# A change to a kernel

A Trainium2 kernel in raw Bass for eight cores. Each change is traced through the code before it is run; then its result is given, and at the end why.

## The inputs

The reference program's inputs, by name, type and shape, before any split over the cores:

~~~text
x: float32 [8, 256, 128]
ctx_1024: float32 [8, 256, 128]
g_xattn: float32 [4]
g_ffn: float32 [4]
L0_xattn_igate_kernel: float32 [384, 4]
L0_xattn_igate_bias: float32 [4]
L0_xattn_fgate_kernel: float32 [384, 4]
L0_xattn_fgate_bias: float32 [4]
L0_xattn_rms_scale: float32 [32]
L0_ffn_router_w: float32 [128, 8]
L0_ffn_w1: float32 [8, 128, 512]
L0_ffn_b1: float32 [8, 512]
L0_ffn_w2: float32 [8, 512, 128]
L0_ffn_b2: float32 [8, 128]
L0_ffn_gamma: float32 [8, 128]
L0_ffn_beta: float32 [8, 128]
L1_xattn_Wq: float32 [128, 128]
L1_xattn_Wk: float32 [128, 128]
L1_xattn_Wv: float32 [128, 128]
L1_ffn_router_w: float32 [32, 128]
L1_ffn_router_bias: float32 [32]
L1_ffn_gate_w: float32 [32, 128, 128]
L1_ffn_up_w: float32 [32, 128, 128]
L1_ffn_down_w: float32 [32, 128, 128]
L1_ffn_sgate_w: float32 [512, 128]
L1_ffn_sup_w: float32 [512, 128]
L1_ffn_sdown_w: float32 [128, 512]
L2_xattn_Wq: float32 [128, 128]
L2_xattn_Wkv: float32 [16, 128]
L2_xattn_Wc: float32 [128, 128]
L2_ffn_q_w: float32 [128, 128]
L2_ffn_q_b: float32 [128]
L2_ffn_k_w: float32 [128, 64]
L2_ffn_k_b: float32 [64]
L2_ffn_v_w: float32 [128, 64]
L2_ffn_v_b: float32 [64]
L2_ffn_o_w: float32 [128, 128]
L2_ffn_o_b: float32 [128]
L2_ffn_router_w: float32 [128, 8]
L2_ffn_router_b: float32 [8]
L2_ffn_w1: float32 [8, 128, 256]
L2_ffn_b1: float32 [8, 256]
L2_ffn_w2: float32 [8, 256, 128]
L2_ffn_b2: float32 [8, 128]
L3_xattn_Wq: float32 [128, 128]
L3_xattn_bq: float32 [128]
L3_xattn_Wk: float32 [128, 128]
L3_xattn_bk: float32 [128]
L3_xattn_Wv: float32 [128, 128]
L3_xattn_bv: float32 [128]
L3_ffn_gate_w: float32 [8, 128]
L3_ffn_lb_bias: float32 [8]
L3_ffn_w1: float32 [8, 128, 128]
L3_ffn_w2: float32 [8, 128, 128]
L3_ffn_cfc: float32 [128, 128]
L3_ffn_cproj: float32 [128, 128]
~~~

## The kernel

This version passes the check below. Parts that the changes do not touch are left out, as marked.

~~~python
from contextlib import ExitStack
import numpy as np
import concourse.bass as bass
from concourse import mybir
F32 = mybir.dt.float32
F16 = mybir.dt.float16
BF16 = mybir.dt.bfloat16
U32 = mybir.dt.uint32
ALU = mybir.AluOpType
ACT = mybir.ActivationFunctionType
X_AXIS = mybir.AxisListType.X
CORES = 8
P = 128
N, D = 256, 128
T = N // P
NHEAD = 16
BLK = 32
HG = P // BLK
GROUPS = NHEAD // HG
# ... lines 20 to 22 left out
SHIFT = 1024.0
G_SCALE = 1024.0
W_SCALE = 64.0
# ... lines 26 to 31 stand in the diff
class Steps:
    def __init__(self, sem):
        self.sem, self.n = sem, 0
    def inc(self, ins):
        ins.then_inc(self.sem, 1)
        self.n += 1
    def link(self, eng, ins):
        ins.then_inc(self.sem, 1)
        self.n += 1
# ... lines 41 to 54 stand in the diff
    st.link(dve, nc.vector.reciprocal(k.std[:, :], k.std[:, :]))
    for t in range(T):
        nc.vector.tensor_scalar(k.xn[:, t, :], k.x[:, t, :], k.mv[:, t, 0:1], k.std[:, t:t + 1],
                                ALU.subtract, ALU.mult).then_inc(k.ln_xn, 1)
    for p in prep:
        p.vector(dve)
def ln_std(nc, k, act, i):
    act.wait_ge(k.ln_var, i + 1)
    nc.scalar.activation(k.std[:, :], k.mv[:, :, 1], ACT.Sqrt, bias=k.ln_eps[:, 0:1]).then_inc(k.ln_std, 1)
def warm_up(nc, k, products, bank=5):
# ... lines 65 to 85 left out
class Loads:
# ... lines 87 to 105 left out
    def make_hi(self, nc, act, p, part=0, parts=1):
        _, _, n, at = self.pieces[p]
# ... lines 108 to 112 left out
        ins = nc.scalar.activation(piece, piece, ACT.Copy, scale=W_SCALE)
# ... lines 114 to 116 left out
        _, _, n, at = self.pieces[p]
        pool.wait_ge(self.s_hi, p + 1)
        for part in range(parts):
# ... lines 120 to 125 left out
    def sync(self, nc, sp, attentions):
# ... lines 127 to 145 left out
        sp.wait_ge(k.l0f_downs, 8)
        for name in ("l2f_dn", "l3f_dn"):
            self.whole(nc, sp, name, k.dn[name[:3]], d[name])
# ... lines 149 to 155 stand in the diff
    W3 = N + P
    SCALE = float(1.0 / np.sqrt(HD))
# ... lines 158 to 171 left out
    s_ctp, s_ctx, s_wkv, s_mask, s_g, s_a, s_abs, s_soft, s_top, s_em, s_ntop, s_tp, s_cols, s_v, s_st, s_lg, s_d, s_c, s_o, s_ss, s_rs = [
# ... lines 173 to 179 left out
    def tensor(pe):
# ... lines 181 to 206 left out
        def weigh(r):
            pe.wait_ge(s_c, r + 1)
            c = cT[r % 2]
            nc.tensor.matmul(out[:, 0, r, :], c[:, 0:P], Vm[:, 0, r, :], start=True, stop=True)
            nc.tensor.matmul(out[:, 1, r, :], c[:, P:N], Vm[:, 0, r, :], start=True, stop=False)
            nc.tensor.matmul(out[:, 1, r, :], c[:, N:W3], Vm[:, 1, r, :], start=False, stop=True).then_inc(s_o, 1)
        def turn(i, src):
            for t in range(T):
                at = NH * (2 * i + t)
                ins = nc.tensor.transpose(cols_psum[:, at:at + NH], src[:, t * P:(t + 1) * P], k.ident[0:NH, 0:NH])
            ins.then_inc(s_tp, 1)
# ... lines 218 to 240 left out
        st = k.act_steps
# ... lines 242 to 250 left out
        nc.scalar.activation(soft, e1, ACT.Ln, bias=1.0).then_inc(s_soft, 1)
# ... lines 252 to 277 left out
        st = k.dve_steps
# ... lines 279 to 315 left out
        at = k.attn[:, :, :].rearrange("p t (h e) -> p t h e", h=NH)
# ... lines 317 to 328 left out
class Feed:
    def __init__(self, nc, k, tag, ln, E, K, kind, router, bias=None, guard=None):
        self.nc, self.k, self.tag, self.ln, self.E, self.K, self.kind = nc, k, tag, ln, E, K, kind
        self.router, self.bias, self.guard = router, bias, guard
        self.s_xh, self.s_xl, self.s_logits, self.s_arg, self.s_exp, self.s_G = k.feed_sems
        self.at = ("l0f", "l1f", "l2f", "l3f").index(tag) + 1
        E, K = self.E, self.K
# ... lines 336 to 367 left out
        nc, st, E, K = self.nc, self.k.dve_steps, self.E, self.K
# ... lines 369 to 387 left out
        nc, k, st, E = self.nc, self.k, self.k.dve_steps, self.E
# ... lines 389 to 411 left out
        at = k.up_at[self.tag] + col
# ... lines 413 to 431 left out
    bank = lambda e, b: k.ps[:, b, 0:N]
# ... lines 433 to 469 left out
    def scalar(act):
        f.inputs_scalar(act, prep)
        f.exp_scalar(act)
        for e in range(E):
            if e >= R:
                act.wait_ge(s_dn, e - R + 1)
            for b in range(NF):
                i = e * NF + b
                act.wait_ge(s_up, i + 1)
                nc.scalar.activation(H[e % R][:, b, :], k.ps[:, b, 0:N], ACT.Gelu, bias=b1[:, i:i + 1],
                                     scale=1.0 / W_SCALE).then_inc(s_act, 1)
                if i % 2:
                    L.make_hi(nc, act, 4 + i // 8, i // 2 % 4, 4)
            if e == 2:
                act.wait_ge(s_gtp, 1)
                nc.scalar.activation(gT, k.ps[0:E, 6, 0:N], ACT.Copy).then_inc(s_gT, 1)
        nc.scalar.preload_act_table_set("sqrt_and_others")
# ... lines 487 to 504 left out
        st = k.dve_steps
# ... lines 506 to 546 left out
class Gated:
    LAGS = {"swiglu": (5, 4, 4), "gelu": (3, 2, 1), "relu2": (4, 4, 4)}
    def __init__(self, nc, k, tag, kind, gi, units, shared, feed, b1=None, b2=None, make=(), ln=None, src=None, done=None):
        self.done = done
# ... lines 551 to 558 left out
        self.at = ("l1f", "l2f", "l3f").index(tag) + 1
# ... lines 560 to 639 left out
        for bank, blocks in banks:
# ... lines 641 to 652 left out
    def scalar(self, act):
# ... lines 654 to 656 left out
        for s in self.steps():
            if s < U:
                bank, n = self.banks(s)[0][0], self.cols(s)
# ... lines 660 to 713 left out
        nc, k, st, E = self.nc, self.k, self.k.dve_steps, self.f.E
# ... lines 715 to 718 left out
        nc, k, f, st, U = self.nc, self.k, self.f, self.k.dve_steps, len(self.units)
# ... lines 720 to 749 left out
    def tensor(pe):
        ln_tensor(nc, k, pe, ln, prep)
        g.tensor(pe)
    def scalar(act):
        g.f.inputs_scalar(act, prep)
        g.scalar(act)
    def pool(pool):
        g.pool(pool)
    def vector(dve):
        ln_vector(nc, k, dve, ln, prep)
        g.f.pads_vector(dve)
        g.f.inputs_vector(dve)
        g.vector(dve)
# ... lines 763 to 765 left out
def values_copy(nc, k, a, bank):
    for t in range(T):
        ins = nc.scalar.activation(a.V[:, t, :, 0:a.dv], values_psum(k, a, bank, t), ACT.Copy)
    return ins
class ContextKeys:
    def __init__(self, nc, k, a, part, bank):
        self.nc, self.k, self.a, self.part, self.bank = nc, k, a, part, bank
        self.s_p, self.s_hi, self.s_packed = a.key_sems[:3]
        self.groups = [(g, k.ps[:, bank, c:c + N]) for g, c in ((2 * part, 0), (2 * part + 1, N))] if part < 2 else None
    def tensor(self, pe):
        nc, k, a = self.nc, self.k, self.a
        pe.wait_ge(k.loads.s[a.in_sem], 16)
        if self.groups:
            for g, out in self.groups:
                ins = nc.tensor.matmul(out, a.w["k"][:, g * P:(g + 1) * P], k.ctxT[:, :], start=True, stop=True)
        else:
            for t in range(T):
                out = k.ps[:, self.bank, t * P:(t + 1) * P]
                ins = nc.tensor.matmul(out, k.ctxT[:, t * P:(t + 1) * P], a.w["v"], start=True, stop=a.bias_v is None)
                if a.bias_v is not None:
                    ins = nc.tensor.matmul(out, k.ones[0:1, :], a.bias_v[0:1, :], start=False, stop=True)
        ins.then_inc(self.s_p, 1)
# ... lines 788 to 804 left out
    def vector(self, dve):
        nc, k, a = self.nc, self.k, self.a
        if not self.groups:
            return
        dve.wait_ge(self.s_hi, self.part + 1)
        if a.after is not None:
            dve.wait_ge(a.after.s_place, a.PLACED)
        for g, kk in self.groups:
            hi = k.hi[:, 4 + g % 2, :]
            if a.bias is None:
                ins = nc.vector.scalar_tensor_tensor(a.K[:, g, :], hi, a.sign_k, kk, ALU.mult, ALU.add)
            else:
                ins = nc.vector.scalar_tensor_tensor(a.K[:, g, :], kk, a.bias[:, 4 + g:5 + g], hi, ALU.add, ALU.add)
        ins.then_inc(self.s_packed, 1)
class ContextChoice:
# ... lines 820 to 823 left out
    def tensor(self, pe):
        nc, k, a = self.nc, self.k, self.a
        pe.wait_ge(k.loads.s[a.in_sem], 16)
        for t in range(T):
            nc.tensor.matmul(self.kv[:, t, :], k.ctxT[:, t * P:(t + 1) * P], a.w["kv"], start=True, stop=True)
        nc.tensor.matmul(k.ps[:, self.banks[0], 0:N], a.w["full"], k.ctxT[:, :], start=True, stop=True).then_inc(self.s_p, 1)
    def spread(self, part):
        return self.k.Kc[:, :, :].rearrange("p t (j r) -> p t j r", j=HG)[:, :, :, 2 + 8 * part:10 + 8 * part]
    def keys(self):
        return self.kv[:, :, 0:8].unsqueeze(2).to_broadcast([P, T, HG, 8])
    def scalar(self, act):
        nc, k = self.nc, self.k
        act.wait_ge(k.s_fill, 3)
        act.wait_ge(self.s_p, 1)
        for part in (0, 2):
            nc.scalar.activation(self.spread(part), self.keys(), ACT.Copy)
        nc.scalar.activation(k.Vc[:, :, 0, :], self.kv[:, :, 8:16], ACT.Copy).then_inc(self.s_hi, 1)
        nc.scalar.activation(k.choice[:, :], k.ps[:, self.banks[0], 0:N], ACT.Copy).then_inc(self.s_hi, 1)
    def vector(self, dve):
        nc, k = self.nc, self.k
        dve.wait_ge(self.s_hi, 1)
        nc.vector.tensor_tensor(self.spread(1), self.keys(), self.spread(0), ALU.subtract)
        nc.vector.tensor_tensor(k.Vc[:, :, 1, :], self.kv[:, :, 8:16], k.Vc[:, :, 0, :], ALU.subtract)
        for a in self.biased:
            dve.wait_ge(k.loads.s[a.in_sem], 16)
# ... lines 849 to 857 stand in the diff
        self.w, self.K, self.V, self.in_sem, self.keys, self.bias, self.bias_v = w, K, V, in_sem, keys, bias, bias_v
# ... lines 859 to 868 stand in the diff
            self.key_sems = [k.sem(f"{tag}_keys_{n}") for n in ("projected", "hi", "packed", "placed")]
            self.s_place = self.key_sems[3]
            self.s_places = [self.s_place] * GROUPS
        if self.own:
            self.s_places = {g: k.sem(f"{tag}_keys_placed{g}") for g in self.DMA_PLACES}
# ... lines 874 to 884 stand in the diff
        return slice(BLK * j, BLK * (j + 1))
    def place_keys(self, nc, sp):
        k = self.k
        sp.wait_ge(k.s_fill, 3)
        for g in self.DMA_PLACES if self.own else range(GROUPS):
            if self.own:
                sp.wait_ge(self.s_prep, self.b_prep + g + 1)
            else:
                sp.wait_ge(self.key_sems[2], g // 2 + 1)
            for j in range(HG):
# ... lines 895 to 900 stand in the diff
        return self.k.ps[:, (7, 5, 4, 7)[g], N:2 * N]
    def proj(self, pe, g):
# ... lines 903 to 984 stand in the diff
            self.score_context(pe)
        for g in range(2 if self.keys == "ctx" else 3):
            self.proj(pe, g)
        if self.mqa:
            self.choose(pe)
# ... lines 990 to 1030 stand in the diff
        if self.bias is not None and g == 0:
            act.wait_ge(self.s_sb, 1)
        if self.bias is None:
            ins = nc.scalar.activation(k.hi[:, g, :], self.q_psum(g), ACT.Copy)
        else:
            ins = nc.scalar.activation(k.hi[:, g, :], self.q_psum(g), ACT.Identity, bias=self.signed[:, g:g + 1], scale=self.sign_q)
        if self.own:
            if g >= 2:
# ... lines 1039 to 1074 stand in the diff
        if self.bias is None:
            ins = nc.vector.scalar_tensor_tensor(k.Qs[:, g, :], k.hi[:, g, :], self.sign_q, self.q_psum(g), ALU.mult, ALU.add)
        else:
            ins = nc.vector.scalar_tensor_tensor(k.Qs[:, g, :], self.q_psum(g), self.bias[:, g:g + 1], k.hi[:, g, :], ALU.add, ALU.add)
        if self.own:
            ins = nc.vector.scalar_tensor_tensor(self.K[:, g, :], self.k_psum(g), self.bias[:, 4 + g:5 + g],
# ... lines 1081 to 1147 stand in the diff
            k.sem(f"{tag}_{x}") for x in ("context_scores", "onehot", "onehot_tp", "onehot_T", "selected", "chosen")]
        as_f16 = lambda u: k.P32[:, u, 0:N].bitcast(F16)
        self.oh = as_f16(0).rearrange("p (t m) -> p t m", t=T)
# ... lines 1151 to 1186 left out
        nc, k, st = self.nc, self.k, self.k.dve_steps
# ... lines 1188 to 1202 left out
def attention_stage(nc, k, a, add, prep=(), pieces=(), after=None):
    def tensor(pe):
        ln_tensor(nc, k, pe, a.ln, prep, after)
        a.tensor(pe)
    def scalar(act):
        ln_scalar(nc, k, act, a.ln, prep)
        a.scalar(act)
    def pool(pool):
        if pieces:
# ... lines 1212 to 1282 stand in the diff
    def vector(dve):
        ln_vector(nc, k, dve, a.ln, prep)
        a.vector(dve)
        g.f.pads_vector(dve)
        dve.wait_ge(lat.s_out, 1)
        nc.vector.tensor_tensor(k.xl[:, :], k.xnT[:, :], k.xh[:, :], ALU.subtract).then_inc(g.f.s_xl, 1)
        g.vector(dve)
# ... lines 1290 to 1300 left out
    out, at = {}, 0
# ... lines 1302 to 1305 left out
def program(nc, d, out):
    with ExitStack() as ctx:
        k = Ctx()
        k.d = d
        def sb(name, shape, dt=F32):
            return ctx.enter_context(nc.sbuf_tensor(name, shape, dt))
        k.sem = lambda name: ctx.enter_context(nc.semaphore(name))
        k.x, k.xn, k.ctx, k.attn = [sb(n, [P, T, D]) for n in ("x", "xn", "ctx", "attn")]
        k.xnT, k.ctxT, k.attnT = [sb(n, [P, N]) for n in ("xnT", "ctxT", "attnT")]
        k.xh, k.xl = sb("x_hi", [P, N], F16), sb("x_lo", [P, N], F16)
        k.stats, k.mv, k.std = sb("stats", [P, T, 6]), sb("mv", [P, T, 2]), sb("std", [P, T])
        k.early = sb("early", [P, sum(EARLY.values())])
        k.consts, k.ones = sb("consts", [P, sum(CONSTS.values())]), sb("ones", [1, P])
        k.Qs, k.hi = sb("Qs", [P, GROUPS, N], F16), sb("hi", [P, GROUPS + 2, N], F16)
# ... lines 1320 to 1322 left out
        k.ident, k.g_all, k.gate_w, k.gate_b, k.rms_w, k.mask, k.head_row = [e[n] for n in (
            "ident", "gates", "gate_w", "gate_b", "rms", "mask", "head_row")]
        k.signs, k.shift_rows, k.iota = e["signs"], e["shift"], e["iota"]
        k.gating = sb("gating", [P, 33 * P], F16)
        k.one_hot, k.identh = k.gating[:, 0:32 * P], k.gating[:, 32 * P:33 * P]
# ... lines 1328 to 1334 left out
        k.up_at, k.dn, at = {}, {}, [0, 0]
# ... lines 1336 to 1338 left out
        at = [0, 0]
# ... lines 1340 to 1343 left out
        k.KZ, context_keys = sb("KZ", [P, GROUPS, HG, N], F16), sb("K", [P, GROUPS, N], F16)
        k.Qaug, k.NM = sb("Qaug", [P, 2, N], F16), sb("NM", [P, 2, T, P], F16)
        k.choice, k.Kc, k.Vc = sb("choice", [P, N]), sb("Kc", [P, T, P], F16), sb("Vc", [P, T, 2, 8], F16)
        V8, V1 = sb("V8", [P, T, NHEAD, BLK]), sb("V1", [P, T, 1, BLK])
        k.P32, k.PH, k.PL = sb("P32", [P, 4, 1024]), sb("PH", [P, 4, 1024], F16), sb("PL", [P, 4, 1024], F16)
        own_keys = k.PL[:, 2:3, :].rearrange("p a (g n) -> p (a g) n", g=GROUPS)
        k.shift_zeros = k.NM[:, :, :, :].rearrange("p r t n -> p (r t n)")
        k.PH_f32, k.PL_f32 = [b[:, :, :].rearrange("p a b -> p (a b)").bitcast(F32) for b in (k.PH, k.PL)]
# ... lines 1352 to 1355 left out
        k.misc, k.small, k.idx_i = sb("misc", [P, 480]), sb("small", [P, 128]), sb("idx_i", [P, T * 8], U32)
        k.cmask = k.Qaug[:, :, :].rearrange("p r n -> p (r n)").bitcast(BF16)[:, 0:N + P]
        k.identb, k.tanh_g, k.mhalf = sb("identb", [P, P], BF16), sb("tanh_g", [P, 8]), sb("minus_half", [P, 8])
        k.ln_eps = sb("ln_eps", [P, 1])
        k.ps = ctx.enter_context(nc.psum_tensor("ps", [P, 8, 512], F32))
        k.ln_var, k.ln_std, k.ln_xn, k.ln_tp, k.ln_T = [k.sem("ln_" + n) for n in ("var", "std", "xn", "tp", "T")]
        k.s_fill, k.s_tanh, k.s_eps = [k.sem(n) for n in ("fill", "tanh", "eps")]
        k.l0f_downs, k.s_done, k.s_stored = k.sem("l0f_down"), k.sem("x_done"), k.sem("stored")
        k.dve_steps, k.act_steps = Steps(k.sem("dve_steps")), Steps(k.sem("act_steps"))
# ... lines 1365 to 1378 stand in the diff
        feed = [Feed(nc, k, "l1f", 3, 32, 4, "softmax_all", w["l1x"]["router"], w["l1x"]["router_b"], (ALU.max, 1e-12)),
                Feed(nc, k, "l2f", None, 8, 2, "softmax_all", w["l2m"]["router"], w["l2m"]["router_b"], (ALU.add, 1e-8)),
                Feed(nc, k, "l3f", 7, 8, 2, "sigmoid", w["l3x"]["router"], w["l3x"]["router_b"], (ALU.add, 1e-6))]
        latent = Latent(nc, k, att[2], w["l2m"]["out"], w["l2m"]["out_b"])
        gated = [Gated(nc, k, "l1f", "swiglu", 3, pairs(0, 36), (0, 1), feed[0], ln=3,
                       make=list(zip((4, 6, 8, 10, 12, 13, 14, 15, 16), range(l1 + 4, len(k.loads.pieces))))),
                 Gated(nc, k, "l2f", "gelu", 5, [(e,) for e in range(8)], (), feed[1], b1=w["l2m"]["b1"],
                       b2=w["l2m"]["b2"][0:8, :], src=latent),
                 Gated(nc, k, "l3f", "relu2", 7, [(0,)] + pairs(1, 9), (0,), feed[2], ln=7, done=k.s_done)]
        early = [ContextKeys(nc, k, att[0], part, (1, 2, 0)[part]) for part in range(3)]
        late = [ContextKeys(nc, k, att[3], part, (1, 1, 0)[part]) for part in range(3)]
        stages = [mlstm(nc, k, early[0]), normed_experts(nc, k, 1, early[1:]),
                  attention_stage(nc, k, att[0], 2, [ContextChoice(nc, k, att[1], att[2:], (0, 1))], (6, 7), k.l0f_var),
                  gated_stage(nc, k, 3, gated[0], late[0:1]),
                  projected_attention_stage(nc, k, att[1], 4, w["l2x"]["out"], att[2], late[1:2]),
                  latent_stage(nc, k, latent, gated[1], late[2:3]), attention_stage(nc, k, att[3], 6), gated_stage(nc, k, 7, gated[2])]
        with nc.Block() as block:
            @block.sync
            def _(sp):
                k.loads.sync(nc, sp, att)
                for t in range(T):
                    sp.wait_ge(k.s_done, t + 1)
                    sp.dma_start(out[t * P:(t + 1) * P, :], k.x[:, t, :]).then_inc(k.s_stored, 16)
# ... lines 1402 to 1432 left out
def joined(spec, parts):
    a = np.zeros((P, sum(spec.values())), np.float32)
    at = 0
    for name, width in spec.items():
        part = parts[name]
# ... lines 1438 to 1440 left out
def layouts(i):
# ... lines 1442 to 1465 left out
    o["early"] = joined(EARLY, dict(
        ident=np.eye(P), gates=np.repeat(np.stack([f(i["g_xattn"]), f(i["g_ffn"])], 1).reshape(1, 8), P, 0),
# ... lines 1468 to 1476 left out
    for part in range(2):
# ... lines 1478 to 1497 left out
    o["l2m"] = joined(L2M, dict(
        q=blocks(half(i["L2_ffn_q_w"]), 4), k=blocks(i["L2_ffn_k_w"], 4), v=f(i["L2_ffn_v_w"]),
        bias=bias_cols(half(i["L2_ffn_q_b"]), i["L2_ffn_k_b"], 4), bias_v=f(i["L2_ffn_v_b"]).reshape(1, -1), out=f(i["L2_ffn_o_w"]),
        out_b=f(i["L2_ffn_o_b"]).reshape(P, 1), router=f(i["L2_ffn_router_w"]), router_b=spread(i["L2_ffn_router_b"]),
        b1=hidden_cols(i["L2_ffn_b1"]), b2=f(i["L2_ffn_b2"])))
    o["l3x"] = joined(L3X, dict(
        q=blocks(i["L3_xattn_Wq"], 8), k=blocks(i["L3_xattn_Wk"], 8), v=f(i["L3_xattn_Wv"]),
        bias=bias_cols(i["L3_xattn_bq"], i["L3_xattn_bk"], 8), bias_v=f(i["L3_xattn_bv"]).reshape(1, -1),
# ... lines 1506 to 1522 left out
~~~

## The check

Each version is built for the chip and then run in the instruction-level simulator with its race detector on. The run must end, and the outputs must be finite and agree with the reference within bounds. A version can fail by a data race, a semaphore race, a deadlock, NaN or inf, wrong values, a read of memory that it has not written, or a refusal by the build. The simulator fills memory that was never written with NaN and refuses most reads of bytes that still belong to an earlier tile. The race detector takes semaphore waits and drains, with what follows from them, as order. Queue order serves between TensorE's matmuls and transposes, except in the row-tile case below; on another engine it does not order a compute instruction's write after an earlier compute instruction's read, whatever the distance. It also counts as data races, when nothing orders them, two engines on one PSUM bank and 32-partition quadrant, reads included; two matmuls from different row tiles of one tiling mode into one bank and quadrant; and two Pool instructions in which different Q7 cores both read or both write the same 16 partitions, the cores being counted from each operand's start partition. A wait on an engine's compute instruction covers its earlier compute instructions. Most reads of SBUF or PSUM bytes last written under another tensor's name are refused, padding included.

## Change 1, to the kernel above

~~~diff
--- before.py
+++ after.py
@@ -26,6 +26,7 @@
 WARM = (0, 9, 10, 9, 8, 2, 9, 13)
 WARM_TURNED = (0, 3, 2, 3, 2, 2, 2, 3)
 WARM_OUT = (4, 1)
+SPLIT_LN = (3, 5, 7)
 WARM_UP = 8
 PIECE = 1024
 RING = 4
@@ -41,14 +42,22 @@
         eng.wait_ge(self.sem, self.n)
 class Ctx:
     pass
+def ln_stats(nc, k, dve, t):
+    st = k.dve_steps
+    st.link(dve, nc.vector.bn_stats(k.stats[:, t, :], k.x[:, t, :]))
+    st.link(dve, nc.vector.bn_aggr(k.mv[:, t, :], k.stats[:, t, :]))
 def ln_vector(nc, k, dve, i, prep=()):
     st = k.dve_steps
-    for t in range(T):
-        ins = nc.vector.bn_stats(k.stats[:, t, :], k.x[:, t, :])
-        st.inc(ins)
-    dve.wait_ge(st.sem, st.n)
-    for t in range(T):
-        ins = nc.vector.bn_aggr(k.mv[:, t, :], k.stats[:, t, :])
+    if i in SPLIT_LN:
+        st.link(dve, nc.vector.bn_stats(k.stats[:, 1, :], k.x[:, 1, :]))
+        ins = nc.vector.bn_aggr(k.mv[:, 1, :], k.stats[:, 1, :])
+    else:
+        for t in range(T):
+            ins = nc.vector.bn_stats(k.stats[:, t, :], k.x[:, t, :])
+            st.inc(ins)
+        dve.wait_ge(st.sem, st.n)
+        for t in range(T):
+            ins = nc.vector.bn_aggr(k.mv[:, t, :], k.stats[:, t, :])
     ins.then_inc(k.ln_var, 1)
     dve.wait_ge(k.ln_var, i + 1)
     dve.wait_ge(k.ln_std, i + 1)
@@ -149,7 +158,7 @@
         for p in range(self.first["l2f"], len(self.pieces)):
             self.piece(nc, sp, p)
         attentions[2].place_keys(nc, sp)
-        sp.wait_ge(attentions[2].done, 1)
+        sp.wait_ge(k.attention_sems[-1], T * 3)
         attentions[3].place_keys(nc, sp)
 def mlstm(nc, k, prep):
     NH, HD = 4, 32
@@ -849,9 +858,10 @@
             nc.vector.tensor_scalar(a.signed[:, 0:4], a.bias[:, 0:4], a.sign_q, None, ALU.mult)
             nc.vector.tensor_scalar(a.signed[:, 4:8], a.bias[:, 4:8], a.sign_k, k.shift_rows, ALU.mult, ALU.add).then_inc(a.s_sb, 1)
 class Attention:
-    DMA_PLACES = (1, 2)
+    DMA_PLACES = (1, 2, 3)
     PLACED = 16 * NHEAD
     UNITS = 2 * GROUPS
+    LAG = 2
     def __init__(self, nc, k, n, tag, ln, kd, dv, scale, w, K, V, in_sem, keys, bias=None, bias_v=None, done=None):
         self.done, self.after = done, None
         self.nc, self.k, self.n, self.tag, self.ln, self.kd, self.dv, self.scale = nc, k, n, tag, ln, kd, dv, scale
@@ -859,10 +869,11 @@
         self.own, self.mqa = keys == "own", keys == "chosen"
         self.sign_q, self.sign_k = [k.signs[:, c:c + 1] for c in ((0, 1) if kd == 8 else (2, 3))]
         (self.s_pj, self.s_hi, self.s_prep, self.s_mx, self.s_rd, self.s_nm, self.s_mt, self.s_qa, self.s_st, self.s_ex,
-         self.s_pv, self.s_ot, self.s_otp) = k.attention_sems
-        self.b_pj = self.b_hi = self.b_prep = self.b_nm = self.b_mt = self.b_qa = self.b_pv = self.b_ot = GROUPS * n
+         self.s_pv, self.s_ot, self.s_otp, self.s_at) = k.attention_sems
+        self.b_pj = self.b_hi = self.b_prep = self.b_nm = self.b_mt = self.b_qa = GROUPS * n
         self.b_mx = self.b_rd = NHEAD * n
-        self.b_st = self.b_ex = self.UNITS * n
+        self.b_st = self.b_ex = self.b_pv = self.UNITS * n
+        self.b_ot, self.b_otp, self.b_at = (T + 1) * n, T * n, T * n
         if bias is not None:
             self.s_sb, self.signed = k.sem(f"{tag}_signed_bias"), k.signed[:, 8 * (n % 2):8 * (n % 2) + 8]
         if keys == "ctx":
@@ -874,11 +885,10 @@
             self.s_v, self.s_vc = [k.sem(f"{tag}_values{x}") for x in ("", "_copied")]
         if self.mqa:
             self.select_sems()
-        self.OT = [k.ps[:, 6 + g % 2, 0:N] for g in range(GROUPS)]
-        self.OS = [k.PL_f32[:, g * N:(g + 1) * N] for g in range(GROUPS)]
-        self.O = k.ps[:, 2:4, :].rearrange("p t (h e) -> p t h e", h=NHEAD)
-        self.MT = [k.ps[:, b, N:N + P].bitcast(F16) for b in (6, 6, 7, 6)]
-        self.mx = k.small[:, 0:16].rearrange("p (r t j) -> p r t j", r=2, t=T)
+        self.OS = [k.PL_f32[:, t * 512:(t + 1) * 512] for t in range(T)]
+        self.O = [k.ps[:, b, :].rearrange("p (h e) -> p h e", h=NHEAD) for b in (6, 1)]
+        self.MT = k.ps[:, 2, 0:P].bitcast(F16)
+        self.mx = k.small[:, 0:16].rearrange("p (r h) -> p r h", r=2)
         self.rs = k.small[:, 16:16 + T * NHEAD].rearrange("p (t h) -> p t h", t=T)
         self.attn = k.attn[:, :, 0:NHEAD * dv].rearrange("p t (h e) -> p t h e", h=NHEAD)
     def head(self, j):
@@ -895,6 +905,9 @@
                 sp.dma_start(k.KZ[self.head(j), g, j, :], self.K[self.head(j), g, :]).then_inc(self.s_places[g], 16)
     def group_keys(self, g):
         return 0 if self.mqa else g
+    def out_psum(self, t, g):
+        bank = 6 if t == 0 else 7 if g < GROUPS - 1 else 0
+        return self.k.ps[:, bank, g * P:(g + 1) * P]
     def q_psum(self, g):
         return self.k.ps[:, (7, 5, 4, 7)[g], 0:N]
     def k_psum(self, g):
@@ -903,82 +916,79 @@
         nc, k = self.nc, self.k
         if g == 3:
             pe.wait_ge(self.s_prep, self.b_prep + 1)
-            if self.own:
-                pe.wait_ge(self.s_vc, 1)
         ins = nc.tensor.matmul(self.q_psum(g), self.w["q"][:, g * P:(g + 1) * P], k.xnT[:, :], start=True, stop=True)
         if self.own:
             ins = nc.tensor.matmul(self.k_psum(g), self.w["k"][:, g * P:(g + 1) * P], k.xnT[:, :], start=True, stop=True)
         ins.then_inc(self.s_pj, 1)
     def own_values(self, pe):
         nc, k, nv = self.nc, self.k, NHEAD * self.dv
-        pe.wait_ge(self.s_prep, self.b_prep + 1)
         for t in range(T):
-            out = k.ps[:, 7, t * P:t * P + nv]
+            out = k.ps[:, 6, t * P:t * P + nv]
             nc.tensor.matmul(out, k.xnT[:, t * P:(t + 1) * P], self.w["v"][:, 0:nv], start=True, stop=False)
             ins = nc.tensor.matmul(out, k.ones[0:1, :], self.bias_v[0:1, 0:nv], start=False, stop=True)
         ins.then_inc(self.s_v, 1)
-    def max_scores(self, pe, g, js):
-        nc, k = self.nc, self.k
-        pe.wait_ge(self.s_prep, self.b_prep + g + 1)
-        if self.keys == "ctx" and g == 0 and js[0] == 0:
-            pe.wait_ge(self.s_place, self.PLACED)
-        if self.own and g in self.DMA_PLACES and js[0] == 0:
-            pe.wait_ge(self.s_places[g], 16 * HG)
+    def max_scores(self, pe, i, js):
+        nc, k, t = self.nc, self.k, i // 2
         for j in js:
-            if 4 * g + j >= 2:
-                pe.wait_ge(self.s_rd, self.b_rd + 4 * g + j - 1)
-            for t in range(T):
-                ins = nc.tensor.matmul(k.ps[:, j % 2, t * N:(t + 1) * N], k.Qs[:, g, t * P:(t + 1) * P],
-                                       k.KZ[:, self.group_keys(g), j, :], start=True, stop=True)
+            if t == 0:
+                pe.wait_ge(self.s_prep, self.b_prep + 2 * (i % 2) + j // 2 + 1)
+            if 4 * i + j >= 2:
+                pe.wait_ge(self.s_rd, self.b_rd + 4 * i + j - 1)
+            g = 2 * (i % 2) + j // 2
+            if self.own and t == 0 and g in self.DMA_PLACES and j % 2 == 0:
+                pe.wait_ge(self.s_places[g], 16 * HG)
+            for x in range(2):
+                ins = nc.tensor.matmul(k.ps[:, j % 2, x * N:(x + 1) * N], k.Qs[:, g, t * P:(t + 1) * P],
+                                       k.KZ[:, self.group_keys(g), 2 * (j % 2) + x, :], start=True, stop=True)
             ins.then_inc(self.s_mx, 1)
-    def turn(self, pe, g):
-        nc, k = self.nc, self.k
-        pe.wait_ge(self.s_nm, self.b_nm + g + 1)
-        if g:
-            pe.wait_ge(self.s_qa, self.b_qa + g)
-        if g == 3:
-            pe.wait_ge(self.s_ot, self.b_ot + 1)
-        for t in range(T):
-            ins = nc.tensor.transpose(self.MT[g][:, t * P:(t + 1) * P], k.NM[:, g % 2, t, :], k.identh)
+    def turn(self, pe, i):
+        nc, k = self.nc, self.k
+        pe.wait_ge(self.s_nm, self.b_nm + i + 1)
+        if i:
+            pe.wait_ge(self.s_ex, self.b_ex + 2 * i - 1)
+        for c in range(2):
+            ins = nc.tensor.transpose(self.MT[:, c * P:(c + 1) * P], k.NM[:, i % 2, c, :], k.identh)
         ins.then_inc(self.s_mt, 1)
     def scores_T(self, pe, u):
-        nc, k, g, hc = self.nc, self.k, u // 2, u % 2
-        if hc == 0:
-            pe.wait_ge(self.s_qa, self.b_qa + g + 1)
-        if g:
+        nc, k, i, c = self.nc, self.k, u // 2, u % 2
+        g = self.group_keys(2 * (i % 2) + c)
+        if c == 0:
+            pe.wait_ge(self.s_qa, self.b_qa + i + 1)
+        if i:
             pe.wait_ge(self.s_ex, self.b_ex + u - 1)
-        elif hc == 1:
+        elif c == 1:
             pe.wait_ge(self.s_prep, self.b_prep + 3)
-        for jj in range(2):
-            keys = k.KZ[:, self.group_keys(g), 2 * hc + jj, :]
-            for t in range(T):
-                ins = nc.tensor.matmul(k.ps[:, 2 + 2 * hc + jj, t * N:(t + 1) * N], keys[:, t * P:(t + 1) * P],
-                                       k.Qaug[:, g % 2, :], start=True, stop=True)
-        ins.then_inc(self.s_st, 1)
-    def weigh(self, pe, g):
-        nc, k = self.nc, self.k
-        pe.wait_ge(self.s_ex, self.b_ex + 2 * g + 2)
-        if g >= 2:
-            pe.wait_ge(self.s_ot, self.b_ot + g - 1)
-        at = 2 * (g % 2)
-        probs = k.P32[:, at:at + 2, :].rearrange("p u (j s q) -> p (u j) s q", j=2, s=T)
         for s in range(T):
             for j in range(HG):
-                ins = nc.tensor.matmul(self.OT[g][self.head(j), :], self.V[:, s, 0 if self.mqa else HG * g + j, :], probs[:, j, s, :],
+                out = k.ps[:, 2 + 2 * c + j // 2, (2 * (j % 2) + s) * P:(2 * (j % 2) + s + 1) * P]
+                ins = nc.tensor.matmul(out, k.KZ[:, g, j, s * P:(s + 1) * P], k.Qaug[:, i % 2, c * P:(c + 1) * P], start=True, stop=True)
+        ins.then_inc(self.s_st, 1)
+    def weigh(self, pe, u):
+        nc, k, t, g = self.nc, self.k, u // 4, u % 4
+        if u == 0 and self.own:
+            pe.wait_ge(self.s_vc, 1)
+        pe.wait_ge(self.s_ex, self.b_ex + u + 1)
+        probs = k.P32[:, u % 4, :].rearrange("p (j s q) -> p j s q", j=HG, s=T)
+        for s in range(T):
+            for j in range(HG):
+                ins = nc.tensor.matmul(self.out_psum(t, g)[self.head(j), :], self.V[:, s, 0 if self.mqa else HG * g + j, :], probs[:, j, s, :],
                                        start=(s == 0), stop=(s == T - 1))
         ins.then_inc(self.s_pv, 1)
-    def turn_out(self, pe, g):
-        nc, k = self.nc, self.k
-        pe.wait_ge(self.s_ot, self.b_ot + g + 1)
-        for t in range(T):
-            ins = nc.tensor.transpose(k.ps[:, 2 + t, g * P:(g + 1) * P], self.OS[g][:, t * P:(t + 1) * P], k.ident)
-        if g == GROUPS - 1:
+    def turn_out(self, pe, t, groups):
+        nc, k = self.nc, self.k
+        bank = (6, 1)[t]
+        for g in groups:
+            pe.wait_ge(self.s_ot, self.b_ot + 1 + t + (t == 1 and g == GROUPS - 1))
+            ins = nc.tensor.transpose(k.ps[:, bank, g * P:(g + 1) * P], self.OS[t][:, g * P:(g + 1) * P], k.ident)
+        if groups[-1] == GROUPS - 1:
             ins.then_inc(self.s_otp, 1)
-    def tensor(self, pe):
+    def tensor(self, pe, between=None):
         nc, k = self.nc, self.k
         pe.wait_ge(self.k.loads.s[self.in_sem], 16)
         pe.wait_ge(self.k.loads.s["gating"], 16)
         pe.wait_ge(self.k.ln_T, self.ln + 1)
+        if self.keys == "ctx":
+            pe.wait_ge(self.s_place, self.PLACED)
         if self.own:
             pe.wait_ge(self.k.s_fill, 4)
         if self.mqa:
@@ -990,41 +1000,32 @@
         self.max_scores(pe, 0, (0, 1))
         if self.keys == "ctx":
             self.proj(pe, 2)
+        if self.own:
+            self.proj(pe, 3)
+            self.own_values(pe)
         self.max_scores(pe, 0, (2, 3))
-        if self.own:
-            self.own_values(pe)
-        else:
+        if not self.own:
             self.proj(pe, 3)
-            self.max_scores(pe, 1, (0, 1))
+        self.max_scores(pe, 1, (0, 1))
         for u in range(self.UNITS):
-            g, hc = u // 2, u % 2
-            if hc == 0:
-                self.turn(pe, g)
-                if (1 if self.own else 0) < g < GROUPS - 1:
-                    self.max_scores(pe, g + 1, (2,))
+            i, c = u // 2, u % 2
+            if c == 0:
+                self.turn(pe, i)
+                if 0 < i < GROUPS - 1:
+                    self.max_scores(pe, i + 1, (2,))
             self.scores_T(pe, u)
-            if self.own and u < 4:
-                if u == 1:
-                    self.max_scores(pe, 1, range(HG))
-                    self.proj(pe, 3)
-                if u == 2:
-                    self.max_scores(pe, 2, (0, 1))
-                if u == 3:
-                    self.max_scores(pe, 2, (2, 3))
-                    self.weigh(pe, 0)
-                    self.max_scores(pe, 3, (0, 1))
-                continue
-            if hc == 0 and g + 1 < GROUPS:
-                self.max_scores(pe, g + 1, (3,) if g else (2, 3))
-            if hc == 1 and g >= 1:
-                self.weigh(pe, g - 1)
-            if hc == 1 and g + 2 < GROUPS:
-                self.max_scores(pe, g + 2, (0, 1))
-        pe.wait_ge(self.s_ex, self.b_ex + self.UNITS - 1)
-        for g in range(GROUPS - 1):
-            self.turn_out(pe, g)
-        self.weigh(pe, GROUPS - 1)
-        self.turn_out(pe, GROUPS - 1)
+            if c == 0 and i + 1 < GROUPS:
+                self.max_scores(pe, i + 1, (3,) if i else (2, 3))
+            if u >= self.LAG:
+                self.weigh(pe, u - self.LAG)
+            if c == 1 and i + 2 < GROUPS:
+                self.max_scores(pe, i + 2, (0, 1))
+        self.turn_out(pe, 0, range(GROUPS))
+        self.weigh(pe, self.UNITS - 2)
+        if between is not None:
+            between(pe)
+        self.weigh(pe, self.UNITS - 1)
+        self.turn_out(pe, 1, range(GROUPS))
     def proj_hi(self, act, g):
         nc, k = self.nc, self.k
         act.wait_ge(self.s_pj, self.b_pj + g + 1)
@@ -1039,36 +1040,36 @@
                 act.wait_ge(self.s_prep, self.b_prep + g - 1)
             ins = nc.scalar.activation(k.hi[:, 4 + g % 2, :], self.k_psum(g), ACT.Identity, bias=self.signed[:, 4 + g:5 + g], scale=self.sign_k)
         ins.then_inc(self.s_hi, 1)
-    def scalar(self, act):
+    def scalar(self, act, between=None):
         nc, k = self.nc, self.k
         for g in range(2 if self.keys == "ctx" else 3):
             self.proj_hi(act, g)
         nc.scalar.preload_act_table_set("exp_and_others")
         if self.mqa:
             self.choice_scalar(act)
+        for g in range(2 if self.keys == "ctx" else 3, GROUPS):
+            self.proj_hi(act, g)
         if self.own:
             act.wait_ge(self.s_v, 1)
-            values_copy(nc, k, self, 7).then_inc(self.s_vc, 1)
-        for g in range(2 if self.keys == "ctx" else 3, GROUPS):
-            if not (self.own and g == 3):
-                self.proj_hi(act, g)
+            values_copy(nc, k, self, 6).then_inc(self.s_vc, 1)
         for u in range(self.UNITS):
             act.wait_ge(self.s_st, self.b_st + u + 1)
             if u >= 4:
-                act.wait_ge(self.s_pv, self.b_pv + u // 2 - 1)
-            hc = u % 2
-            s = k.ps[:, 2 + 2 * hc:4 + 2 * hc, :].rearrange("p a b -> p (a b)")
+                act.wait_ge(self.s_pv, self.b_pv + u - 3)
+            c = u % 2
+            s = k.ps[:, 2 + 2 * c:4 + 2 * c, :].rearrange("p a b -> p (a b)")
             nc.scalar.activation(k.P32[:, u % 4, :], s, ACT.Exp, scale=self.scale).then_inc(self.s_ex, 1)
-            if self.own and u == 1:
-                self.proj_hi(act, 3)
-            if u in (3, 5):
-                self.copy_out(act, u // 2 - 1)
-        self.copy_out(act, 2)
-        self.copy_out(act, 3)
+            if u == 5:
+                self.copy_out(act, 0, 0, GROUPS)
+        self.copy_out(act, 1, 0, GROUPS - 1)
+        if between is not None:
+            between(act)
+        self.copy_out(act, 1, GROUPS - 1, GROUPS)
         nc.scalar.preload_act_table_set("sqrt_and_others")
-    def copy_out(self, act, g):
-        act.wait_ge(self.s_pv, self.b_pv + g + 1)
-        self.nc.scalar.activation(self.OS[g], self.OT[g], ACT.Copy).then_inc(self.s_ot, 1)
+    def copy_out(self, act, t, a, b):
+        act.wait_ge(self.s_pv, self.b_pv + GROUPS * t + b)
+        bank = 6 if t == 0 else 7 if a == 0 else 0
+        self.nc.scalar.activation(self.OS[t][:, a * P:b * P], self.k.ps[:, bank, a * P:b * P], ACT.Copy).then_inc(self.s_ot, 1)
     def pack(self, dve, g):
         nc, k = self.nc, self.k
         dve.wait_ge(self.s_hi, self.b_hi + g + 1)
@@ -1081,67 +1082,69 @@
                                                  k.hi[:, 4 + g % 2, :], ALU.add, ALU.add)
             if g not in self.DMA_PLACES:
                 k.dve_steps.link(dve, ins)
-            for j in range(0 if g in self.DMA_PLACES else HG):
-                ins = nc.vector.tensor_copy(k.KZ[self.head(j), g, j, :], self.K[self.head(j), g, :])
+                for j in range(HG):
+                    ins = nc.vector.tensor_copy(k.KZ[self.head(j), g, j, :], self.K[self.head(j), g, :])
         if self.mqa and g == 0:
             for j in range(2, HG):
                 ins = nc.vector.tensor_copy(k.KZ[self.head(j), 0, j, :], self.chosen_keys[self.head(j), :])
         ins.then_inc(self.s_prep, 1)
-    def maxima(self, dve, g, js):
+    def maxima(self, dve, i, js):
         nc, k = self.nc, self.k
         for j in js:
-            dve.wait_ge(self.s_mx, self.b_mx + 4 * g + j + 1)
-            nc.vector.tensor_reduce(self.mx[:, g % 2, :, j], k.ps[:, j % 2, :].rearrange("p (t n) -> p t n", t=T), X_AXIS,
+            dve.wait_ge(self.s_mx, self.b_mx + 4 * i + j + 1)
+            nc.vector.tensor_reduce(self.mx[:, i % 2, 2 * j:2 * j + 2], k.ps[:, j % 2, :].rearrange("p (h n) -> p h n", h=2), X_AXIS,
                                     ALU.max).then_inc(self.s_rd, 1)
-    def shifts(self, dve, g):
+    def shifts(self, dve, i):
         nc, k, st = self.nc, self.k, self.k.dve_steps
-        dve.wait_ge(self.s_rd, self.b_rd + 4 * g + 4)
-        if g >= 2:
-            dve.wait_ge(self.s_mt, self.b_mt + g - 1)
-        nm = k.NM[:, g % 2, :, :].rearrange("p t (j r) -> p t j r", r=BLK)
-        full = k.small[:, 56:64].rearrange("p (t j) -> p t j", t=T)
-        for out in (full, nm[:, :, :, 0]):
-            ins = nc.vector.tensor_scalar(out, self.mx[:, g % 2, :, :], -1.0 / SHIFT, None, ALU.mult)
-        st.link(dve, ins)
-        nc.vector.tensor_tensor(nm[:, :, :, 1], full, nm[:, :, :, 0], ALU.subtract).then_inc(self.s_nm, 1)
-    def shift_q(self, dve, g):
-        nc, k = self.nc, self.k
-        dve.wait_ge(self.s_mt, self.b_mt + g + 1)
-        if g >= 2:
-            dve.wait_ge(self.s_st, self.b_st + 2 * g - 2)
-        nc.vector.tensor_tensor(k.Qaug[:, g % 2, :], self.MT[g], k.Qs[:, g, :], ALU.add).then_inc(self.s_qa, 1)
-    def vector(self, dve):
-        nc, k, st, dv = self.nc, self.k, self.k.dve_steps, self.dv
+        dve.wait_ge(self.s_rd, self.b_rd + 4 * i + 4)
+        if i >= 2:
+            dve.wait_ge(self.s_mt, self.b_mt + i - 1)
+        nm = k.NM[:, i % 2, :, :].rearrange("p g (j r) -> p (g j) r", r=BLK)
+        st.link(dve, nc.vector.tensor_scalar(nm[:, :, 0], self.mx[:, i % 2, :], -1.0 / SHIFT, None, ALU.mult))
+        nc.vector.scalar_tensor_tensor(nm[:, :, 1], self.mx[:, i % 2, :], -1.0 / SHIFT, nm[:, :, 0], ALU.mult,
+                                       ALU.subtract).then_inc(self.s_nm, 1)
+    def shift_q(self, dve, i):
+        nc, k, t = self.nc, self.k, i // 2
+        dve.wait_ge(self.s_mt, self.b_mt + i + 1)
+        if i >= 2:
+            dve.wait_ge(self.s_st, self.b_st + 2 * i - 2)
+        two = lambda v: v.rearrange("p (g q) -> p g q", g=2)
+        nc.vector.tensor_tensor(two(k.Qaug[:, i % 2, :]), two(self.MT), k.Qs[:, 2 * (i % 2):2 * (i % 2) + 2, t * P:(t + 1) * P],
+                                ALU.add).then_inc(self.s_qa, 1)
+    def finish(self, dve, t):
+        nc, st, dv = self.nc, self.k.dve_steps, self.dv
+        dve.wait_ge(self.s_otp, self.b_otp + t + 1)
+        st.link(dve, nc.vector.reciprocal(self.rs[:, t, :], self.O[t][:, :, dv]))
+        nc.vector.tensor_tensor(self.attn[:, t], self.O[t][:, :, 0:dv], self.rs[:, t, :].unsqueeze(2).to_broadcast([P, NHEAD, dv]),
+                                ALU.mult).then_inc(self.s_at, 1)
+        dve.wait_ge(self.s_at, self.b_at + t + 1)
+    def vector(self, dve, between=None):
         if self.mqa:
             self.choice_vector(dve)
         self.pack(dve, 0)
+        self.pack(dve, 1)
         if self.own:
-            self.maxima(dve, 0, (0, 1))
-        self.pack(dve, 1)
-        self.maxima(dve, 0, range(2 if self.own else 0, HG))
-        for g in range(GROUPS):
-            self.shifts(dve, g)
-            if g == 0:
+            self.pack(dve, 2)
+        self.maxima(dve, 0, (0, 1))
+        if self.own:
+            self.pack(dve, 3)
+        self.maxima(dve, 0, (2, 3))
+        for i in range(GROUPS):
+            self.shifts(dve, i)
+            if i == 0 and not self.own:
                 self.pack(dve, 2)
-            elif g + 1 < GROUPS and not (g == 1 and self.own):
-                self.maxima(dve, g + 1, (0,))
-            self.shift_q(dve, g)
-            if g == 0:
-                if not self.own:
-                    self.pack(dve, 3)
+            elif i + 1 < GROUPS:
+                self.maxima(dve, i + 1, (0,))
+            self.shift_q(dve, i)
+            if i == 0 and not self.own:
+                self.pack(dve, 3)
                 self.maxima(dve, 1, range(HG))
-            elif g == 1 and self.own:
-                self.pack(dve, 3)
-                self.maxima(dve, 2, range(HG))
-            elif g + 1 < GROUPS:
-                self.maxima(dve, g + 1, range(1, HG))
-        dve.wait_ge(self.s_otp, self.n + 1)
-        st.link(dve, nc.vector.reciprocal(self.rs, self.O[:, :, :, dv]))
-        ins = nc.vector.tensor_tensor(self.attn, self.O[:, :, :, 0:dv], self.rs.unsqueeze(3).to_broadcast([P, T, NHEAD, dv]), ALU.mult)
-        if self.done is not None:
-            ins.then_inc(self.done, 1)
-        else:
-            st.link(dve, ins)
+            elif i + 1 < GROUPS:
+                self.maxima(dve, i + 1, range(1, HG))
+        self.finish(dve, 0)
+        if between is not None:
+            between(dve)
+        self.finish(dve, 1)
     def select_sems(self):
         k, tag = self.k, self.tag
         self.s_score, self.s_oh, self.s_ohtp, self.s_ohT, self.s_sel, self.s_chosen = [
@@ -1212,71 +1215,84 @@
             pool.wait_ge(a.s_nm, a.b_nm + 1)
         for p in pieces:
             k.loads.make_lo(nc, pool, p, 4)
+    def add_tile(dve, t):
+        k.dve_steps.link(dve, nc.vector.scalar_tensor_tensor(k.x[:, t, :], k.attn[:, t, :], k.tanh_g[:, add:add + 1], k.x[:, t, :],
+                                                             ALU.mult, ALU.add))
     def vector(dve):
         ln_vector(nc, k, dve, a.ln, prep)
-        a.vector(dve)
-        k.dve_steps.link(dve, nc.vector.scalar_tensor_tensor(k.x[:, :, :], k.attn[:, :, :], k.tanh_g[:, add:add + 1], k.x[:, :, :],
-                                                             ALU.mult, ALU.add))
+        def between(dve):
+            add_tile(dve, 0)
+            ln_stats(nc, k, dve, 0)
+        a.vector(dve, between)
+        add_tile(dve, 1)
     return dict(tensor=tensor, scalar=scalar, gpsimd=pool, vector=vector)
 def projected_attention_stage(nc, k, a, add, w_out, later, prep=()):
-    s_at = a.done
     s_tp, s_T, s_o = [k.sem(f"{a.tag}_{n}") for n in ("attn_tp", "attn_T", "projected")]
+    turned, out = [k.ps[:, b, 0:P] for b in (6, 7)], [k.ps[:, b, 0:P] for b in (3, 4)]
+    def turn(pe, t):
+        pe.wait_ge(a.s_at, a.b_at + t + 1)
+        nc.tensor.transpose(turned[t], k.attn[:, t, :], k.ident).then_inc(s_tp, 1)
+    def project(pe, t):
+        pe.wait_ge(s_T, t + 1)
+        nc.tensor.matmul(out[t], k.attnT[:, t * P:(t + 1) * P], w_out, start=True, stop=True).then_inc(s_o, 1)
+    def copy(act, t):
+        act.wait_ge(s_tp, t + 1)
+        nc.scalar.activation(k.attnT[:, t * P:(t + 1) * P], turned[t], ACT.Copy).then_inc(s_T, 1)
     def tensor(pe):
         ln_tensor(nc, k, pe, a.ln, prep)
-        a.tensor(pe)
+        a.tensor(pe, lambda pe: turn(pe, 0))
+        project(pe, 0)
         warm_up(nc, k, WARM_OUT[0])
-        pe.wait_ge(s_at, 1)
-        for t in range(T):
-            ins = nc.tensor.transpose(k.ps[:, 0, t * P:(t + 1) * P], k.attn[:, t, :], k.ident)
-        ins.then_inc(s_tp, 1)
+        turn(pe, 1)
         warm_up(nc, k, WARM_OUT[1])
-        pe.wait_ge(s_T, 1)
-        for t in range(T):
-            ins = nc.tensor.matmul(k.ps[:, 1, t * P:(t + 1) * P], k.attnT[:, t * P:(t + 1) * P], w_out, start=True, stop=True)
-        ins.then_inc(s_o, 1)
+        project(pe, 1)
     def scalar(act):
         ln_scalar(nc, k, act, a.ln, prep)
-        a.scalar(act)
-        act.wait_ge(s_tp, 1)
-        nc.scalar.activation(k.attnT[:, :], k.ps[:, 0, 0:N], ACT.Copy).then_inc(s_T, 1)
+        a.scalar(act, lambda act: copy(act, 0))
+        copy(act, 1)
     def pool(pool):
         nc.gpsimd.memset(later.V[:, :, :, later.dv:later.dv + 1], 1.0)
         nc.gpsimd.memset(later.V[:, :, :, later.dv + 1:BLK], 0.0).then_inc(k.s_fill, 1)
     def vector(dve):
         ln_vector(nc, k, dve, a.ln, prep)
         a.vector(dve)
-        dve.wait_ge(s_o, 1)
-        k.dve_steps.link(dve, nc.vector.scalar_tensor_tensor(k.x[:, :, :], k.ps[:, 1, 0:N].rearrange("p (t d) -> p t d", t=T),
-                                                             k.tanh_g[:, add:add + 1], k.x[:, :, :], ALU.mult, ALU.add))
+        for t in range(T):
+            dve.wait_ge(s_o, t + 1)
+            k.dve_steps.link(dve, nc.vector.scalar_tensor_tensor(k.x[:, t, :], out[t], k.tanh_g[:, add:add + 1], k.x[:, t, :],
+                                                                 ALU.mult, ALU.add))
+            if t == 0:
+                ln_stats(nc, k, dve, 0)
     return dict(tensor=tensor, scalar=scalar, gpsimd=pool, vector=vector)
 class Latent:
     def __init__(self, nc, k, a, w_out, b_out):
         self.nc, self.k, self.a, self.w_out, self.b_out = nc, k, a, w_out, b_out
-        self.s_at = a.done
         self.s_tp, self.s_T, self.s_o, self.s_out = [k.sem(f"{a.tag}_{n}") for n in ("attn_tp", "attn_T", "projected", "tokens_T")]
         self.rows = NHEAD * a.dv
 def latent_stage(nc, k, lat, g, prep=()):
     a, rows = lat.a, lat.rows
+    turned = [k.ps[0:rows, b, 0:P] for b in (6, 7)]
+    def turn(pe, t):
+        pe.wait_ge(a.s_at, a.b_at + t + 1)
+        nc.tensor.transpose(turned[t], k.attn[:, t, 0:rows], k.ident).then_inc(lat.s_tp, 1)
+    def copy(act, t):
+        act.wait_ge(lat.s_tp, t + 1)
+        nc.scalar.activation(k.attnT[0:rows, t * P:(t + 1) * P], turned[t], ACT.Copy).then_inc(lat.s_T, 1)
     def tensor(pe):
         ln_tensor(nc, k, pe, a.ln, prep)
-        a.tensor(pe)
+        a.tensor(pe, lambda pe: turn(pe, 0))
         warm_up(nc, k, WARM_OUT[0])
-        pe.wait_ge(lat.s_at, 1)
-        for t in range(T):
-            ins = nc.tensor.transpose(k.ps[0:rows, 0, t * P:(t + 1) * P], k.attn[:, t, 0:rows], k.ident)
-        ins.then_inc(lat.s_tp, 1)
+        turn(pe, 1)
         warm_up(nc, k, WARM_OUT[1])
-        pe.wait_ge(lat.s_T, 1)
-        nc.tensor.matmul(k.ps[:, 1, 0:N], lat.w_out[0:rows, :], k.attnT[0:rows, :], start=True, stop=True).then_inc(lat.s_o, 1)
+        pe.wait_ge(lat.s_T, T)
+        nc.tensor.matmul(k.ps[:, 3, 0:N], lat.w_out[0:rows, :], k.attnT[0:rows, :], start=True, stop=True).then_inc(lat.s_o, 1)
         g.tensor(pe)
     def scalar(act):
         ln_scalar(nc, k, act, a.ln, prep)
-        a.scalar(act)
-        act.wait_ge(lat.s_tp, 1)
-        nc.scalar.activation(k.attnT[0:rows, :], k.ps[0:rows, 0, 0:N], ACT.Copy).then_inc(lat.s_T, 1)
+        a.scalar(act, lambda act: copy(act, 0))
+        copy(act, 1)
         act.wait_ge(lat.s_o, 1)
-        nc.scalar.activation(k.xh[:, :], k.ps[:, 1, 0:N], ACT.Identity, bias=lat.b_out).then_inc(g.f.s_xh, 1)
-        nc.scalar.activation(k.xnT[:, :], k.ps[:, 1, 0:N], ACT.Identity, bias=lat.b_out).then_inc(lat.s_out, 1)
+        nc.scalar.activation(k.xh[:, :], k.ps[:, 3, 0:N], ACT.Identity, bias=lat.b_out).then_inc(g.f.s_xh, 1)
+        nc.scalar.activation(k.xnT[:, :], k.ps[:, 3, 0:N], ACT.Identity, bias=lat.b_out).then_inc(lat.s_out, 1)
         g.scalar(act)
     def pool(pool):
         g.pool(pool)
@@ -1365,14 +1381,14 @@
         k.feed_sems = [k.sem("feed_" + n) for n in ("x_hi", "x_lo", "logits", "exp_arg", "exp", "gates")]
         k.gated_sems = [k.sem("gated_" + n) for n in ("gate_parts", "gates_tp", "gates_T")]
         k.attention_sems = [k.sem("att_" + n) for n in ("proj", "proj_hi", "packed", "max_scores", "maxima", "shifts", "turned",
-                                                        "q_shifted", "scores_T", "probs", "weighed", "out_copied", "out_turned")]
+                                                        "q_shifted", "scores_T", "probs", "weighed", "out_copied", "out_turned", "attn")]
         k.loads = Loads(nc, k)
         pairs = lambda a, b: [(e, e + 1) for e in range(a, b, 2)]
         l1, l2, l3 = [k.loads.first[t] for t in ("l1f", "l2f", "l3f")]
         att = [Attention(nc, k, 0, "l1x", 2, 8, 8, float(1 / np.sqrt(8.0)), w["l1x"], context_keys, V8, "l1x", "ctx"),
-               Attention(nc, k, 1, "l2x", 4, 8, 8, float(1 / np.sqrt(8.0)), w["l2x"], None, V1, "l2x", "chosen", done=k.sem("l2x_attn")),
+               Attention(nc, k, 1, "l2x", 4, 8, 8, float(1 / np.sqrt(8.0)), w["l2x"], None, V1, "l2x", "chosen"),
                Attention(nc, k, 2, "l2m", 5, 4, 4, 0.5, w["l2m"], own_keys, V4, "l2m", "own", bias=w["l2m"]["bias"],
-                         bias_v=w["l2m"]["bias_v"], done=k.sem("l2m_attn")),
+                         bias_v=w["l2m"]["bias_v"]),
                Attention(nc, k, 3, "l3x", 6, 8, 8, float(1 / np.sqrt(128.0)), w["l3x"], context_keys, V8, "l3x", "ctx", bias=w["l3x"]["bias"],
                          bias_v=w["l3x"]["bias_v"])]
         att[3].after = att[0]
~~~

### Trace

1. The diff, hunk by hunk.
- `SPLIT_LN`, `ln_stats`, `ln_vector`: tile 0 of `stats`/`mv` moves to the preceding stage for LN 3, 5 and 7.
- Loads: SP waits on `k.attention_sems[-1]` for `T * 3`.
- `Attention`: `DMA_PLACES` gains 3, `LAG` is 2, a shared `s_at` appears, and the semaphore bases, `OS`, `O` (banks 6, 1), `MT` (bank 2) and `mx` change.
- `out_psum`: banks 6, 7 and 0. `own_values` moves to bank 6.
- `max_scores`, `turn`, `scores_T`, `weigh`, `turn_out`, `tensor`: index i now covers one query tile and two groups.
- ACT: `values_copy` and `copy_out` are rearranged.
- DVE: `pack`, `maxima`, `shifts`, `shift_q`, `finish` and `vector` are reordered.
- Stage functions: `between` hooks, banks 6/7 for turned outputs and 3/4 for projections, latent output in bank 3.
- Construction: one extra semaphore; the two `done` semaphores go.

2. LN split. Is tile 0 ready at LN 3, 5 and 7? Attention stages 2 and 6 call `ln_stats(..., 0)` in `between`; projected stage 4 calls it after its first add. Each `add_tile` is linked, and so are `bn_stats` and `bn_aggr`. The later tile-1 aggregate increments `ln_var`, and that wait covers the earlier instruction. All three indices have a producer.

3. Layout. For i=0, j=0,1 use group 0 and j=2,3 group 1; i=1 uses groups 2,3; i=2 and 3 repeat these for t=1. The maximum for (j,x) goes to 2j+x = 4(j//2)+2(j%2)+x, which is (group, head). `NM` merges `(g j)` with step 32, since 4×32=128. Score columns are j*256+s*128, matching `(j s q)`. For u=2i+c, u//4 is t and u%4 is the group; u=5 gives t=1, group 1. The two `shifts` operations write the fp16 high part, then fp32 value minus high part, with a link between. Values agree.

4. Max-score banks 0/1. Use 4i+j waits for `s_rd` 4i+j-1, the reduction two uses earlier: use 2 needs 1, use 9 needs 8, use 15 needs 14. `mx[0]` is rewritten by maxima(2), whose scores follow `turn(0)` on PE, and that waited for `s_nm`. The old reads of `mx` are ordered.

5. Bank 2 holds both MT and c=0 scores. `turn(1)` waits for `s_ex` 1 (unit 0), `turn(3)` for 5 (unit 4). Scores then wait for `s_qa`, after DVE read MT. Meanwhile ACT may read banks 4,5 only. `NM` reuse at i=2 waits for `s_mt` 1; `Qaug` at i=2 waits for `s_st` 2, at i=3 for 4. The bank and the buffers are safe.

6. Is there a cycle at start? In the own case PE issues proj 0-2, max(0,0..1), proj 3, values, max(0,2..3), max(1,0..1). DVE packs 0-2, reduces two, packs 3, reduces two, then shifts. Max(1,0) needs `s_prep` 3 and `s_rd` 3, both available. In the ctx case pack 2 follows `shifts(0)`, which needs only four maxima; max(1,0) then passes before `turn(0)`. Pack 3 follows `shift_q(0)`, and max(1,2) waits for `s_prep` 4 after `scores_T(0)`. No circle.

7. DMA places. Groups 1, 2 and 3 get semaphores; PE waits for them at j%2==0 with t=0. Group 0 is copied by DVE. SP's wait for 6 on `s_at` is two increments for each of three attentions, so att 2's KZ reads are finished before att 3's keys are placed. The moved `s_place` wait needs packs from earlier stages and nothing from its own.

8. Outputs. Weigh 0..5 run in the loop, then 6 and 7. `copy_out(0)` waits for `s_pv` 4 and the next weigh is in bank 7. `copy_out(1,0,3)` waits for 7; weigh 7 writes bank 0. `s_ot` totals 3, matching `(T + 1) * n`. Exp at u=4 waits for pv 1, at u=7 for pv 4. `own_values` uses bank 6, and weigh 0 waits for `s_vc`. Each quadrant has only one accumulation group open at a time.

9. Between hooks. PE's `turn(0)` waits for `s_at` 1, hence for `finish(0)` to have read bank 6. ACT's copy follows `s_pv` 7, already issued by PE. `turn(1)` into bank 7 follows `finish(1)`, whose input needed both final ACT copies. Projections use banks 3 and 4 after exp read them. The order closes.

10. Bank 1 across the stage edge. `turn_out(pe, 1, ...)` writes bank 1 and `finish(1)` reads it on DVE twice: the reciprocal of `self.O[t][:, :, dv]`, then the multiply. In att 0 PE has no later work in that stage. Next is `gated_stage(nc, k, 3, gated[0], late[0:1])`; `late[0]` has bank 1, from `(1, 1, 0)[part]`. `ContextKeys.tensor` has only `pe.wait_ge(k.loads.s[a.in_sem], 16)` before matmuls into both halves of bank 1. Which wait covers `finish(1)`? The last PE waits were `s_ot`, on ACT, before the transposes; nothing in the printed tensor code waits for `s_at`. Formerly O sat in banks 2 and 3, so this prep did not meet it. The body of `ln_tensor` is left out: had it waited for `ln_xn` before the preps, the read would be covered. The optional `after` argument, passed only for stage 2, suggests that no such default wait stands there. The Trainium skill's PSUM page says that two engines on one bank and quadrant collide, reads included.

11. Other edges. `late[1]` follows a gated stage. `late[2]` uses bank 0, whose ACT copy precedes the `s_T` 2 that PE awaited. Latent output in bank 3 is read twice by ACT, the second time after `s_xh`; the gated banks and waits are left out, so that stays open.

12. Weighing. Layout, counts and start order hold. One access without a printed order is PE's context-key matmul into bank 1 against DVE's last normalization of att 0. If the preps are issued ahead of the LN wait, that conflict is reported on any schedule. The forecast is a data race on bank 1, with real doubt left by the unseen `ln_tensor`.

Verdict before the run: it fails with a data race (chance of passing: 42 in 100).

### Result

The version failed with a data race.

~~~text
PsumBankConflict: PSUM bank conflict (core 0): DVE READ(ps) and the earlier PE WRITE(ps) both use PSUM bank 1, partitions 0-31, and nothing orders them: the earlier instruction is PE instruction #443 and engine DVE is only synchronized with PE instructions through #441.
Prior Instruction I-754 :  PE Matmult out=[dt.float32@ps_set+768:[[4096, 128], [1, 256]]] in=[dt.float32@ctxT_set:[[256, 128], [1, 256]], dt.float32@w_l3x_set+640:[[1304, 128], [1, 128]]] start_tensor_calc=True stop_tensor_calc=True tile_size=(128, 128) tile_position=(0, 0)  update:S[l3x_keys_projected]++1
Current Instruction I-3120 : DVE Reciprocal wait:S[att_out_turned]>=2 out=[dt.float32@small_set+32:[[128, 128], [1, 16]]] in=[dt.float32@ps_set+520:[[4096, 128], [32, 16]]]  update:S[dve_steps]++1
~~~

## Trying a fix

Step 10 found this: instruction #443, signalling `l3x_keys_projected`, is `late[0]`'s matmul into bank 1; I-3120 is `finish(1)`'s reciprocal there. PE needs a wait for `s_at` 2. `ContextKeys.tensor` supplies it through `a.after`, keeping the new bank layout and leaving `early` untouched.

~~~diff
--- before.py
+++ after.py
@@ -785,4 +785,6 @@
         nc, k, a = self.nc, self.k, self.a
         pe.wait_ge(k.loads.s[a.in_sem], 16)
+        if a.after is not None:
+            pe.wait_ge(a.after.s_at, a.after.b_at + T)
         if self.groups:
             for g, out in self.groups:
~~~

The wait is for 0 + 2 on `s_at`, raised by `finish(1)`'s multiply, so it covers the reciprocal too. `finish(1)` needs only PE work issued before `late[0]`, so no circle forms; `late[1]` and `late[2]` find the count passed. The remaining risk is a second fault the first one hid, chiefly the latent output's second ACT read of bank 3 against gated matmuls whose banks are left out. A pass is likelier than not. Chance of passing: 82 in 100.

The patched version passed the check.

The run confirms that the one added wait clears the conflict and that bank 3 for the latent output raises none; it was not run on a chip. The patch cures the fault: both reads of `finish(1)` now precede `late[0]`. For `late[1]` and `late[2]` the wait adds no order. It gives up `late[0]`'s overlap with att 0's last normalization. `gated_stage`'s `tensor`, before `ln_tensor`, is another place for it.

## Why change 1 failed

The rule is the checker's and the Trainium skill's PSUM page's: two engines on one bank and quadrant, reads included, must be ordered. In the passing kernel `self.O` was `k.ps[:, 2:4, :]`, so this prep wrote another bank than the one DVE read.

A chip could be harmed: for accesses that overlap in time that page gives a collision error and bad reads, and the two matmuls cover all 512 columns, so they can also overwrite unread outputs.

The trace in hindsight. Step 10 decided it, and it holds.

One clause is false, without effect: step 5 says that ACT may read banks 4,5 only, but while `turn(3)` writes bank 2, ACT can have passed unit 5 and be in `copy_out(0)`, which reads bank 6. Bank 2 stays safe. Recounted: `s_rd` needs 1, 8 and 14, SP's wait for 6 on `s_at`, `s_ot` 3 per attention, weigh 0 to 5 in the loop.

Step 10 inferred the left-out `ln_tensor` from its `after` argument. The first result settles that doubt: nothing ordered the prep after the read. Its clause that nothing in the printed tensor code waits for `s_at` holds for this stage edge only: the `turn` functions of `projected_attention_stage` and `latent_stage` do wait for it, after `late[0]`. Step 11 left the latent output in bank 3 open because gated lines are left out. The patched version keeps that placement and passes, so no fault of it showed in the simulator.

To carry over. When a change moves a stage's last PSUM read to another bank, list the banks that the next stage's prefetched matmuls write and find the TensorE wait that covers that read. A wait for the copy that fed the transposes does not cover it.
